# A change to a kernel

A Trainium2 kernel in raw Bass. Each change is traced through the code before it is run; then its result is given, and at the end why.

## The inputs

From the reference program:

~~~python
kernel_name = 'mk_hybrid_d1_jaxref_r8_484a71'
~~~

The reference program's inputs, by name, type and shape:

~~~text
L0_attn_a_x: float32 [4, 256, 512]
L0_attn_a_w_attn: float32 [1536, 512]
L0_attn_a_w_proj: float32 [512, 512]
L0_attn_a_adapter_wte: float32 [10, 512]
L0_attn_a_gating: float32 [1]
L0_attn_b_in_proj_w: float32 [18560, 512]
L0_attn_b_conv_w: float32 [10240, 1, 4]
L0_attn_b_conv_b: float32 [10240]
L0_attn_b_dt_bias: float32 [128]
L0_attn_b_A_log: float32 [128]
L0_attn_b_D: float32 [128]
L0_attn_b_norm_w: float32 [8192]
L0_attn_b_out_w: float32 [512, 8192]
L0_ffn_weight: float32 [512, 512]
L0_ffn_bias: float32 [512]
L0_ffn_centroids: float32 [64, 512]
L0_ffn_assignments: int32 [512]
~~~

## The kernel

This version passes the check below. Parts that the changes do not touch are left out, as marked.

~~~python
from contextlib import ExitStack
import numpy as np
import concourse.bass as bass
from concourse import mybir
F32 = mybir.dt.float32
F32R = mybir.dt.float32r
BF16 = mybir.dt.bfloat16
I32 = mybir.dt.int32
ALU = mybir.AluOpType
ACT = mybir.ActivationFunctionType
AX = mybir.AxisListType
P = 128
B, T, C = 4, 256, 512
ROWS = B * T
NT = ROWS // P
KT = C // P
EPS = 1e-5
MASKED = -1e30
HEADS, HD = 32, 16
SLOT = 32
# ... lines 21 to 23 left out
NCL = 64
THRESHOLD = 0.01
TEMPERATURE = 0.1
# ... lines 27 to 30 left out
BLK = 3 * P
# ... lines 32 to 47 left out
class Shared:
    pass
def build_layernorm(nc, sh, ctx, tag, bank0, n=NT, into=None, banks=2, xn=None):
    ln = Shared()
    ln.n = n
    ln.stats = ctx.enter_context(nc.sbuf_tensor(tag + "_stats", [P, NT, 6], F32))
    ln.mv = ctx.enter_context(nc.sbuf_tensor(tag + "_mv", [P, NT, 2], F32))
    ln.xn = xn
    if xn is None:
        ln.xn = ctx.enter_context(nc.sbuf_tensor(tag + "_xn", [P, 2, C], F32))
    ln.hi, ln.lo = into or [ctx.enter_context(nc.sbuf_tensor(tag + name, [P, KT, n * P], F32R))
                            for name in ("_xnT_hi", "_xnT_lo")]
    ln.bank0 = bank0
    ln.s = {k: sh.sem(f"{tag}_{k}") for k in ("stat", "veps", "rstd", "shift", "xn", "turned", "hi", "lo")}
    def stats_dve(dve, t):
        layernorm_stats(nc, dve, sh.x, t, ln.stats, ln.mv, ln.s, 0)
    def rstd_pool(pool, t):
        layernorm_rstd(pool, t, ln.mv, sh.mhalf, ln.s, 0)
    def normalize_act(act, t):
        act.wait_ge(ln.s["shift"], t + 1)
        at_least(act, ln.s["turned"], t - 1)
        act.activation(ln.xn[:, t % 2, :], sh.x[:, t, :], ACT.Identity, scale=ln.mv[:, t, 1:2],
                       bias=ln.mv[:, t, 0:1]).then_inc(ln.s["xn"], 1)
    def turn_pe(pe, t):
        pe.wait_ge(ln.s["xn"], t + 1)
        at_least(pe, ln.s["lo"], t + 1 - banks)
        for k in range(KT):
            last = pe.transpose(sh.ps[:, ln.bank0 + t % banks, k * P:(k + 1) * P],
                                ln.xn[:, t % 2, k * P:(k + 1) * P], sh.ident[:, :])
        last.then_inc(ln.s["turned"], 1)
    def place(t):
        return slice((t % ln.n) * P, (t % ln.n + 1) * P)
    def psum(t):
        return sh.ps[:, ln.bank0 + t % banks, :].rearrange("p (k c) -> p k c", k=KT)
    def hi_act(act, t):
        act.wait_ge(ln.s["turned"], t + 1)
        act.copy(ln.hi[:, :, place(t)], psum(t)).then_inc(ln.s["hi"], 1)
    def lo_dve(dve, t):
        dve.wait_ge(ln.s["hi"], t + 1)
        dve.tensor_tensor(ln.lo[:, :, place(t)], psum(t), ln.hi[:, :, place(t)].bitcast(F32),
                          ALU.subtract).then_inc(ln.s["lo"], 1)
    ln.stats_dve, ln.rstd_pool, ln.normalize_act = stats_dve, rstd_pool, normalize_act
    ln.turn_pe, ln.hi_act, ln.lo_dve, ln.place = turn_pe, hi_act, lo_dve, place
    return ln
def three_pass(pe, out, lhs, rhs, tiles=KT):
    for k in range(tiles):
        (lh, ll), (rh, rl) = lhs(k), rhs(k)
        pe.matmul(out, lh, rh, start=(k == 0), stop=False)
        pe.matmul(out, lh, rl, start=False, stop=False)
        last = pe.matmul(out, ll, rh, start=False, stop=(k == tiles - 1))
    return last
def build_attention(nc, sh, ins):
    with ExitStack() as ctx:
        def sb(name, shape, dt=F32):
            return ctx.enter_context(nc.sbuf_tensor("att_" + name, shape, dt))
        sem = lambda name: sh.sem("att_" + name)
        ps, x = sh.ps, sh.x
# ... lines 105 to 117 left out
        def isb(name, shape, dt=F32):
            return inner.enter_context(nc.sbuf_tensor("att_" + name, shape, dt))
        with inner:
# ... lines 121 to 123 left out
            NRAW = 4
            wq_raw = isb("w_raw", [P, NRAW, C])
            wq_hi, wq_lo = isb("w_hi", [P, 3, KT, C], F32R), isb("w_lo", [P, 3, KT, C], F32R)
            cos, sin = isb("cos", [P, 2, HD]), isb("sin", [P, 2, HD])
            rows = isb("rows", [P, 2, 2, HEADS, SLOT])
# ... lines 129 to 134 left out
            made, misc = sem("made"), sem("misc_in")
            pool_padded, dve_padded = sem("pool_padded"), sem("dve_padded")
            w_hi_done, w_lo_pool, w_lo_dve = sem("w_hi_done"), sem("w_lo_pool"), sem("w_lo_dve")
            pre_done = sem("pre_done")
            proj, roped, rope_added, v_done = sem("proj"), sem("roped"), sem("rope_added"), sem("v_done")
            turned, turn_out = sem("turned"), sem("turn_out")
# ... lines 141 to 475 left out
        w_raw = sb("wp_raw", [P, 2, C])
        w_hi, w_lo = sb("wp_hi", [P, KT, C], F32R), sb("wp_lo", [P, KT, C], F32R)
# ... lines 478 to 526 left out
        def _(pool):
            def split_w(k):
                pool.wait_ge(wp_in[k], 16)
                pool.tensor_copy(w_hi[:, k, :], w_raw[:, k % 2, :]).then_inc(wp_hi, 1)
                pool.wait_ge(wp_hi, k + 1)
                pool.tensor_tensor(w_lo[:, k, :], w_raw[:, k % 2, :], w_hi[:, k, :].bitcast(F32), ALU.subtract)\
                    .then_inc(wp_lo, 1)
            for i in range(NI):
                pool.wait_ge(exped, i + 1)
                for cols in (slice(0, P), slice(T, BLK)):
                    diag = probs[:, i % 3, :, cols]
                    last = pool.affine_select(out=diag, in_=diag, compare_op=ALU.is_ge, fill=0.0, base=0,
                                              pattern=[[0, 4], [1, P]], channel_multiplier=-1)
# ... lines 540 to 543 left out
        def _(act):
            for i in range(n_steps):
# ... lines 546 to 549 left out
                for stage, t in side.get(i, []):
                    if stage == "a_scores":
                        act.wait_ge(aux_free, first_use[(stage, t)] + 1)
                        act.activation(ea[:, t % 2, :, :], ea[:, t % 2, :, :], ACT.Exp,
                                       scale=4.0 / float(np.sqrt(np.float32(C)))).then_inc(a_exp, 1)
        @block.vector
        def _(dve):
            def bank(n):
                return ps[:, 6 + n % 2, :]
            def run(stage, t):
                n = first_use[(stage, t)]
                dve.wait_ge(aux, n + uses[stage])
                if stage == "m_turn":
                    cols = qT[:, :, t * P:(t + 1) * P]
# ... lines 564 to 699 left out
def build_ffn(nc, sh, ins, tag, out=None):
    with ExitStack() as ctx:
        def sb(name, shape, dt=F32):
            return ctx.enter_context(nc.sbuf_tensor(f"{tag}_{name}", shape, dt))
        sem = lambda name: sh.sem(f"{tag}_{name}")
        ps, x = sh.ps, sh.x
        ln = build_layernorm(nc, sh, ctx, tag + "_ln", 6)
        w_raw = sb("w_raw", [P, KT, C])
        w_hi, w_lo = sb("w_hi", [P, KT, C], F32R), sb("w_lo", [P, KT, C], F32R)
        c_raw = sb("c_raw", [P, KT, P])
        c_hi, c_lo = sb("c_hi", [P, KT, P], F32R), sb("c_lo", [P, KT, P], F32R)
        bias = sb("bias", [P, C])
        assigned, assigned_f = sb("assigned", [NCL, C], I32), sb("assigned_f", [NCL, C])
        cluster_id = sb("cluster_id", [NCL, 1])
        one_hot = sb("one_hot", [NCL, C], BF16)
        logits_T = sb("logits_T", [NCL, ROWS])
        prob = sb("prob", [P, NT, NCL])
        row = sb("row", [P, 4, NT])
        best = sb("best", [P, NCL])
        best_c = sb("best_c", [NCL, 1])
        chosen = sb("chosen", [NCL, P], BF16)
        mask, bias_m = sb("mask", [P, C]), sb("bias_m", [P, C])
        part, bias_hit = sb("part", [P, 2, C]), sb("bias_hit", [P, 2, C])
        w_in, c_in, misc = sem("w_in"), sem("c_in"), sem("misc_in")
        made, w_hi_done, w_lo_done, c_done = sem("made"), sem("w_hi_done"), sem("w_lo_done"), sem("c_done")
        hot, logits, logits_out, turned = sem("hot"), sem("logits"), sem("logits_out"), sem("turned")
        sm, ex, best_T, mask_ps, masked = sem("sm"), sem("exp"), sem("best_T"), sem("mask_ps"), sem("masked")
        dense, dense_read, summed = sem("dense"), sem("dense_read"), sem("summed")
# ... lines 728 to 743 left out
        def _(pool):
            pool.memset(c_raw[:, :, :], 0.0).then_inc(made, 1)
            pool.iota(cluster_id[:, :], pattern=[[0, 1]], base=0, channel_multiplier=1,
                      allow_small_or_imprecise_dtypes=True).then_inc(made, 1)
# ... lines 748 to 785 left out
        def _(dve):
# ... lines 787 to 798 left out
            lg = ps[:, 2, :].rearrange("p (t c) -> p t c", c=NCL)
            def wide(a):
                return a.unsqueeze(2).broadcast_to([P, NT, NCL])
# ... lines 802 to 835 left out
        def _(pe):
            def cluster_logits(half):
                pe.wait_ge(ln.s["lo"], 4 * half + 4)
                if half == 0:
                    pe.wait_ge(c_done, 2)
                cols = slice(half * 512, (half + 1) * 512)
                three_pass(pe, ps[:, half, :], lambda k: (c_hi[:, k, :], c_lo[:, k, :]),
                           lambda k: (ln.hi[:, k, cols], ln.lo[:, k, cols])).then_inc(logits, 1)
            def dense_rows(t):
                if t == 0:
                    pe.wait_ge(w_lo_done, KT)
                if t == 3:
                    pe.wait_ge(logits_out, 2)
                at_least(pe, dense_read, t - 4)
                three_pass(pe, ps[:, BANKS[t % 5], :],
                           lambda k: (ln.hi[:, k, t * P:(t + 1) * P], ln.lo[:, k, t * P:(t + 1) * P]),
                           lambda k: (w_hi[:, k, :], w_lo[:, k, :])).then_inc(dense, 1)
# ... lines 853 to 857 left out
            pe.wait_ge(logits_out, 2)
# ... lines 859 to 861 left out
            last.then_inc(turned, 1)
            for t in range(3):
                dense_rows(t)
            pe.wait_ge(sm, 6)
            pe.transpose(ps[0:NCL, 6, 0:P], best[:, :], sh.ident[:, :]).then_inc(best_T, 1)
            dense_rows(3)
            pe.wait_ge(sm, 10)
            pe.wait_ge(hot, 2)
            pe.matmul(ps[:, 7, :], chosen[:, :], one_hot[:, :], start=True, stop=True).then_inc(mask_ps, 1)
            for t in range(4, NT):
                dense_rows(t)
LEAD = 5
NEXT = [(kind, k) for k in range(1, PAIRS + 1) for kind in "xg"] + [("b", 0), ("c", 0)]
CONVS = [it for it in NEXT if it[0] != "g"]
RAW = 3
WCOLS = len(CONVS) * (MK + 1) + PAIRS
AUX = ([("out", 0, i) for i in range(2)] + [("cb", b) for b in range(B)] + [("out", 0, i) for i in (2, 3)]
       + [("x", 0, h) for h in range(2)] + [("var", h) for h in range(2)]
       + [(kind, k, i) for k in range(1, PAIRS) for kind, n in (("out", 4), ("x", 2)) for i in range(n)])
# ... lines 881 to 885 left out
def stream_order():
    tile = {"g": lambda g, k: g * PAIRS + k, "x": lambda g, k: NXT + g * PAIRS + k,
            "b": lambda g, k: 2 * NXT + g, "c": lambda g, k: 2 * NXT + MG + g}
    order = [2 * NXT + 2 * MG, tile["b"](0, 0), tile["c"](0, 0), tile["x"](0, 0), tile["g"](0, 0)]
    for g in range(MG):
        for kind, k in NEXT:
            gg, kk = (g + 1, 0) if kind in "bc" or k == PAIRS else (g, k)
# ... lines 893 to 898 stand in the diff
            return ctx.enter_context(nc.sbuf_tensor("mix_" + name, shape, dt))
        sem = lambda name: sh.sem("mix_" + name)
        ps, x = sh.ps, sh.x
        w_stream, wo_stream = ins["w_in_stream"], ins["w_out_T"]
        cum_rows = nc.dram_tensor("cum_rows", (MH, ROWS), F32, kind="Internal").ap()
        xnT_hi = sb("xnT_hi", [P, KT, ROWS], F32R)
        xnT_lo = sb("xnT_lo", [P, KT, ROWS], F32R)
# ... lines 906 to 910 left out
        w_raw = sb("w_raw", [P, RAW, KT * P])
        w_hi, w_lo = sb("w_hi", [P, 2, KT, P], F32R), sb("w_lo", [P, 2, KT, P], F32R)
        w_arrived, projected = [sem(f"w_arrived{n}") for n in range(RAW)], sem("projected")
        w_hi_done, w_lo_done = sem("w_hi_done"), sem("w_lo_done")
        wo_raw = sb("wo_raw", [P, 2, C])
        wo_hi, wo_lo = sb("wo_hi", [P, 4, C], F32R), sb("wo_lo", [P, 4, C], F32R)
# ... lines 917 to 919 left out
        bT, cT = sb("bT", [P, ROWS]), sb("cT", [P, ROWS])
        spread = sb("spread", [P, 2, B, BLK])
        cb = sb("cb", [P, B, BLK])
        decay = sb("decay", [P, 2, B, BLK])
        xT = sb("xT", [P, 2, ROWS])
        x_dt = sb("x_dt", [P, NT, P])
        gated = sb("gated", [P, 2, ROWS])
        g_hi, g_lo = sb("g_hi", [P, 4, ROWS], F32R), sb("g_lo", [P, 4, ROWS], F32R)
        square = sb("square", [P, ROWS])
# ... lines 929 to 932 left out
        u = sb("u", [P, NT, C])
# ... lines 934 to 939 left out
        exped, selected, mixed, y_done = sem("exped"), sem("selected"), sem("mixed"), sem("y_done")
        aux, aux_free, u_read = sem("aux"), sem("aux_free"), sem("u_read")
        y_skip, y_gated, g_hi_done, g_lo_done = sem("y_skip"), sem("y_gated"), sem("g_hi_done"), sem("g_lo_done")
        squared, summed = sem("squared"), sem("squares_summed")
# ... lines 944 to 951 stand in the diff
        head, shifts = sb("head", [MH, 3]), sb("shifts", [MH, 4])
        z, e, poly, dt = (wide(u[:, :, :], "t c", n) for n in range(4))
        e2, factor, da = (wide(decay[:, :, :, :], "a b c", n) for n in range(3))
        cum, ones = squares, wide(spread[:, :, :, :], "a b c", 0)
        dt_in, c_in, dt_split = sem("dt_in"), sem("c_in"), sem("dt_split")
# ... lines 957 to 959 left out
        DT_READY, CUM_READY = 5, 8
        DT_BANKS = (6, 7, 4, 5)
        block = ctx.enter_context(nc.Block())
# ... lines 963 to 969 left out
            return 2 * (NEXT.index(item) % 2)
        def gate_in(last, k):
            if last and k >= PAIRS - 2:
                return PAIRS - 1 if k == PAIRS - 1 else None
# ... lines 974 to 979 stand in the diff
                return LEAD_AUX + AUX_FIRST.index(use)
            return LEAD_AUX + len(AUX_FIRST) - len(AUX) + len(AUX) * g + AUX.index(use)
        TAIL = n_aux(MG, AUX[0]) - 2
        def slots_free(g, k):
# ... lines 984 to 989 left out
        def over_groups(engine, body):
            body(0, True, False)
            with engine.Fori(1, MG - 1) as g:
# ... lines 993 to 998 left out
        def _(sp):
            def load_w(n, at):
                at_least(sp, w_lo_done, n - RAW)
                sp.dma_start(w_raw[:, at % RAW, :], w_stream[bass.ds(n, 1), :, :]).then_inc(w_arrived[at % RAW], 16)
            def load_wo(g, k):
                at_least(sp, wo_lo_done, PAIRS * g + k - 1)
                sp.dma_start(wo_raw[:, k % 2, :], wo_stream[bass.ds(PAIRS * g + k, 1), :, :])\
                    .then_inc(wo_arrived[k % 2], 16)
            def load_spread(g, k, a):
                head = GHEADS * g + 2 * k + a
                at_least(sp, exped, head - 1)
                row = cum_rows[bass.ds(head, 1), :].broadcast_to([P, ROWS]).rearrange("p (b t) -> p b t", t=T)
                sp.dma_start(spread[:, a, :, 0:T], row).then_inc(spread_in[a], 16)
# ... lines 1012 to 1027 left out
                    if more:
                        load_spread(g, k + 1, 1)
                for dg, j in w[2 * PAIRS:]:
                    load_w(LEAD + len(NEXT) * (g + dg) + j, LEAD + j)
            def store_cum(half):
# ... lines 1033 to 1038 stand in the diff
            sp.dma_start(lead_w[:, :], ins["lead_w"]).then_inc(c_in, 16)
            for n in range(1, RAW + 1):
                sp.dma_start(w_raw[:, n % RAW, :], w_stream[n, :, :]).then_inc(w_arrived[n % RAW], 16)
            sp.dma_start(consts[:, :, :], ins["consts"]).then_inc(c_in, 16)
            sp.dma_start(norm_w[:, :, :], ins["norm_w"]).then_inc(c_in, 16)
            load_w(RAW + 1, RAW + 1)
            load_w(RAW + 2, RAW + 2)
            store_cum(0)
            load_w(RAW + 3, RAW + 3)
            store_cum(1)
            sp.wait_ge(cum_stored, 32)
            over_groups(sp, body)
# ... lines 1051 to 1057 stand in the diff
                one = ones1[:, 0:1].unsqueeze(2).broadcast_to([P, KT, P])
                pool.tensor_tensor(w_hi[:, at % 2, :, :], raw, one, ALU.mult).then_inc(w_hi_done, 1)
                pool.wait_ge(w_hi_done, n)
                pool.tensor_tensor(w_lo[:, at % 2, :, :], raw, w_hi[:, at % 2, :, :].bitcast(F32),
                                   ALU.subtract).then_inc(w_lo_done, 1)
            def raw_uses(at):
                return at // RAW + (1 if at % RAW else 0)
            def split_ahead(g, dg, j):
                split_w(LEAD + len(NEXT) * (g + dg) + j, LEAD + j, len(NEXT) // RAW * (g + dg) + raw_uses(LEAD + j))
            def wo_low(g, k):
                pool.wait_ge(wo_hi_done, PAIRS * g + k + 1)
                pool.tensor_tensor(wo_lo[:, k % 4, :], wo_raw[:, k % 2, :], wo_hi[:, k % 4, :].bitcast(F32),
                                   ALU.subtract).then_inc(wo_lo_done, 1)
            def gate_pair(g, k):
                pair = PAIRS * g + k
                for half in range(2):
                    cols = slice(half * 512, (half + 1) * 512)
                    pool.wait_ge(silu_g, 2 * pair + half + 1)
                    pool.wait_ge(y_skip, 2 * pair + half + 1)
                    pool.tensor_tensor(gated[:, k % 2, cols], xT[:, k % 2, cols], gated[:, k % 2, cols], ALU.mult)\
                        .then_inc(y_gated, 1)
                for half in range(2):
                    cols = slice(half * 512, (half + 1) * 512)
                    pool.wait_ge(g_hi_done, 2 * pair + half + 1)
                    pool.tensor_tensor(g_lo[:, k % 4, cols], gated[:, k % 2, cols],
                                       g_hi[:, k % 4, cols].bitcast(F32), ALU.subtract).then_inc(g_lo_done, 1)
            def add_square(g, k):
                if k:
                    pool.wait_ge(squared, PAIRS * g + k + 1)
                    pool.tensor_tensor(squares[:, :], squares[:, :], square[:, :], ALU.add).then_inc(summed, 1)
# ... lines 1088 to 1091 left out
            def causal(g, k, a):
                for b in range(B):
                    blocks = spread[:, a, b, :].rearrange("p (i c) -> p i c", c=P)
                    last = pool.affine_select(out=blocks[:, 0::2, :], in_=blocks[:, 0:2, :], compare_op=ALU.is_ge,
                                              fill=MASKED, base=0, pattern=[[0, 2], [1, P]], channel_multiplier=-1)
                last.then_inc(selected, 1)
            def body(g, first, last):
# ... lines 1099 to 1103 left out
                for k in range(PAIRS):
# ... lines 1105 to 1110 left out
                    elif not first:
# ... lines 1112 to 1125 left out
                        causal(g, k + 1, 1)
                for dg, j in w[2 * PAIRS:]:
                    split_ahead(g, dg, j)
            def add_linear(half):
# ... lines 1130 to 1149 stand in the diff
            for n in range(4, LEAD + 2):
                split_w(n, n, raw_uses(n))
            over_groups(pool, body)
            add_square(MG - 1, PAIRS - 1)
            group_rstd(MG - 1, TAIL + 4 + 2)
# ... lines 1155 to 1161 stand in the diff
                act.wait_ge(convolved, 6 * (n_cv + 1))
                act.activation(dst, dst, ACT.Silu).then_inc(silu_x, 1)
            def silu_gate(n_prod, dst):
                for half in range(2):
                    act.wait_ge(projected, 2 * (n_prod - 1) + half + 1)
# ... lines 1167 to 1170 left out
            def exps(g, k, a, batches):
# ... lines 1172 to 1175 left out
                for b in batches:
                    act.activation(decay[:, a, b, 0:T], spread[:, a, b, 0:T], ACT.Exp,
                                   bias=cur_ncum[:, 2 * b, hc:hc + 1])
                    last = act.activation(decay[:, a, b, T:BLK], spread[:, a, b, T:BLK], ACT.Exp,
                                          bias=cur_ncum[:, 2 * b + 1, hc:hc + 1])
                if batches[-1] == B - 1:
                    last.then_inc(exped, 1)
            def scale_wo(g, k, first):
# ... lines 1184 to 1188 left out
                act.activation(raw, raw, ACT.Identity, scale=cur_norm[:, k:k + 1]).then_inc(wo_scaled, 1)
                act.wait_ge(wo_scaled, n)
                act.activation(wo_hi[:, k % 4, :], raw, ACT.Identity).then_inc(wo_hi_done, 1)
            def high(g, k, first):
                if not (first and k < 4):
                    act.wait_ge(aux, slots_free(g, k))
                for half in range(2):
                    cols = slice(half * 512, (half + 1) * 512)
                    act.wait_ge(y_gated, 2 * (PAIRS * g + k) + half + 1)
                    act.activation(g_hi[:, k % 4, cols], gated[:, k % 2, cols], ACT.Identity).then_inc(g_hi_done, 1)
            def square_pair(g, k, first):
                act.wait_ge(y_gated, 2 * (PAIRS * g + k + 1))
                if k == 0:
                    if not first:
                        act.wait_ge(aux, n_aux(g, ("var", 1)) + 1)
                    act.activation(squares[:, :], gated[:, k % 2, :], ACT.Square).then_inc(squared, 1)
                else:
                    at_least(act, summed, (PAIRS - 1) * g + k - 1)
                    act.activation(square[:, :], gated[:, k % 2, :], ACT.Square).then_inc(squared, 1)
            def load_exp():
                act.activation(table[:, :], ones1[:, :], ACT.Exp)
            def body(g, first, last):
                act.wait_ge(cur_ready, g + 1)
                for k in range(PAIRS):
                    has_next = not (last and k == PAIRS - 1)
                    buf = (k + 1) % 2
                    if has_next:
                        w, bias = cur_conv(("x", k + 1))
# ... lines 1217 to 1242 left out
                if not last:
                    for kind, dst in (("b", bT), ("c", cT)):
                        w, bias = cur_conv((kind, 0))
                        for half in range(2):
                            tap0(n_product(g, (kind, 0)), dst, w, bias, half, bank_of((kind, 0)))
                    for kind, dst in (("b", bT), ("c", cT)):
                        silu_conv(n_conv(g, (kind, 0)), dst[:, :])
                    load_exp()
            def dt_exponential(half):
                cols = slice(half * 512, (half + 1) * 512)
                act.wait_ge(dt_proj, half + 1)
                act.activation(e[:, cols], ps[:, 4 + half, :], ACT.Abs, bias=head[:, 0:1]).then_inc(dt_abs, 1)
                act.activation(z[:, cols], ps[:, 4 + half, :], ACT.Relu, bias=head[:, 0:1]).then_inc(dt_abs, 1)
                act.wait_ge(dt_abs, 2 * half + 2)
                act.activation(e[:, cols], e[:, cols], ACT.Exp, scale=-1.0).then_inc(dt_exp, 1)
                act.wait_ge(dt_exp, half + 1)
                act.activation(e2[:, cols], e[:, cols], ACT.Square).then_inc(dt_factor, 1)
            def dt_factors(half):
                cols = slice(half * 512, (half + 1) * 512)
                for n, (scale, _, _) in enumerate(SOFTPLUS):
# ... lines 1263 to 1265 left out
                    act.activation(factor[:, (n % 2) * 512:(n % 2 + 1) * 512], e[:, cols], ACT.Square, scale=scale,
                                   bias=shifts[:, n:n + 1]).then_inc(dt_factor, 1)
            def dt_to_rows(n):
                half, which = n // 2, n % 2
                act.wait_ge(dt_turned, n + 1)
                dst, scale = ((dt_rows, 1.0), (ncum_rows, -1.0))[which]
# ... lines 1272 to 1280 stand in the diff
                if t == 7:
                    dt_exponential(0)
                mln.hi_act(act, t)
                if t == 2:
                    act.wait_ge(c_in, 5 * 16)
                    act.activation(head[:, 2:3], head[:, 1:2], ACT.Exp).then_inc(rate_done, 1)
# ... lines 1287 to 1290 left out
            for n, dst in ((1, bT), (2, cT), (3, xT[:, 0, :])):
# ... lines 1292 to 1296 left out
            for n, dst in ((1, bT[:, :]), (2, cT[:, :]), (3, xT[:, 0, :])):
                silu_conv(n - 1, dst)
            silu_gate(4, gated[:, 0, :])
# ... lines 1300 to 1302 left out
        def _(dve):
            def conv_taps(n_cv, dst, w, half, bank=0):
                dve.wait_ge(tapped, 2 * n_cv + half + 1)
                d = dst[:, half * 512:(half + 1) * 512].rearrange("p (b t) -> p b t", t=T)
                src = ps[:, bank + half, :].rearrange("p (b t) -> p b t", t=T)
                for shift in range(1, MK):
# ... lines 1309 to 1311 left out
                    dve.scalar_tensor_tensor(out=d[:, :, shift:T], in0=src[:, :, 0:T - shift],
                                             scalar=w[:, MK - 1 - shift:MK - shift], in1=d[:, :, shift:T],
                                             op0=ALU.mult, op1=ALU.add).then_inc(convolved, 1)
            def scale_x(before, first_head):
                for half in range(2):
                    dve.wait_ge(aux, before + half + 1)
                    dtb = dt_rows[:, 4 * half:4 * half + 4, bass.ds(first_head, 2)]
                    dve.tensor_tensor(x_dt[:, 4 * half:4 * half + 4, :].rearrange("p t (h c) -> p t h c", c=MP),
                                      aux_bank(half).rearrange("p (t h c) -> p t h c", t=4, c=MP),
                                      dtb.unsqueeze(3).broadcast_to([P, 4, 2, MP]), ALU.mult).then_inc(aux_free, 1)
# ... lines 1322 to 1324 left out
            def mix(g, k, a):
                head = GHEADS * g + 2 * k + a
                dve.wait_ge(exped, head + 1)
                dve.tensor_tensor(decay[:, a, :, :], decay[:, a, :, :], cb[:, :, :], ALU.mult).then_inc(mixed, 1)
            def take_cb(g, batches):
                for b in batches:
                    dve.wait_ge(aux, n_aux(g, ("cb", b)) + 1)
                    dve.tensor_copy(cb[:, b, :], aux_of(("cb", b))[:, 0:BLK]).then_inc(aux_free, 1)
# ... lines 1333 to 1359 left out
            def body(g, first, last):
# ... lines 1361 to 1368 left out
                for k in range(PAIRS):
# ... lines 1370 to 1389 left out
                    if k == 0:
                        dve.wait_ge(aux_free, n_aux(g, ("cb", B - 1)) + 1)
# ... lines 1392 to 1395 left out
                    for half in range(2):
                        dve.wait_ge(y_done, 2 * pair + half + 1)
                        cols = slice(half * 512, (half + 1) * 512)
                        dve.scalar_tensor_tensor(out=xT[:, k % 2, cols], in0=xT[:, k % 2, cols],
                                                 scalar=cur[:, d_col:d_col + 1], in1=ps[:, 4 + half, :],
                                                 op0=ALU.mult, op1=ALU.add).then_inc(y_skip, 1)
                if not last:
                    for kind, dst in (("b", bT), ("c", cT)):
                        for half in range(2):
                            conv_taps(n_conv(g, (kind, 0)), dst, cur_w((kind, 0)), half, bank_of((kind, 0)))
                        if kind == "b":
                            scale_x(n_aux(g, ("x", PAIRS - 1, 0)), GHEADS * g + GHEADS)
            def dt_and_sums(half):
                cols = slice(half * 512, (half + 1) * 512)
                base, done = CUM_READY * half, 5 * half
                dve.wait_ge(dt_factor, done + 1)
                for n, (_, _, rest) in enumerate(SOFTPLUS):
                    dve.wait_ge(dt_factor, done + n + 2)
                    if n:
                        dve.wait_ge(dt_step, base + n)
                    dve.scalar_tensor_tensor(out=poly[:, cols], in0=factor[:, (n % 2) * 512:(n % 2 + 1) * 512],
                                             scalar=rest, in1=poly[:, cols] if n else e2[:, cols],
                                             op0=ALU.add, op1=ALU.mult).then_inc(dt_step, 1)
                dve.wait_ge(dt_step, base + 4)
                dve.wait_ge(dt_sum, half + 1)
                dve.scalar_tensor_tensor(out=dt[:, cols], in0=poly[:, cols], scalar=-1.0, in1=z[:, cols],
                                         op0=ALU.mult, op1=ALU.add).then_inc(dt_step, 1)
                dve.wait_ge(dt_step, base + DT_READY)
                dve.wait_ge(rate_done, 1)
                dve.tensor_scalar(da[:, cols], dt[:, cols], head[:, 2:3], -1.0, ALU.mult, ALU.mult).then_inc(dt_step, 1)
                dve.wait_ge(dt_step, base + 6)
                dve.wait_ge(ones_made, 2)
                for b in (2 * half, 2 * half + 1):
# ... lines 1429 to 1440 stand in the diff
                for half in range(2):
                    conv_taps(n - 1, dst, lead_w[:, (n - 1) * MK:n * MK], half, 2 if n == 2 else 0)
            dve.wait_ge(dt_out, 4)
            scale_x(0, 0)
# ... lines 1445 to 1457 left out
        def _(pe):
            readers = [None, None]
            def product(n, at, reader, halves=(0, 1)):
                pe.wait_ge(w_lo_done, n)
                if 0 in halves:
                    readers.append(reader)
                before = readers[-3]
                if 1 in halves:
                    readers.pop(0)
                kind, count = before or ("none", 0)
                for half in halves:
                    if kind == "conv":
                        pe.wait_ge(convolved, 6 * count + 3 * half + 3)
                    if kind == "gate":
                        pe.wait_ge(silu_g, 2 * count + half + 1)
                    cols = slice(half * 512, (half + 1) * 512)
                    three_pass(pe, ps[:, 2 * ((at + 1) % 2) + half, :],
                               lambda k: (w_hi[:, at % 2, k, :], w_lo[:, at % 2, k, :]),
                               lambda k: (xnT_hi[:, k, cols], xnT_lo[:, k, cols])).then_inc(projected, 1)
# ... lines 1477 to 1479 left out
            def turn_x(uses, conv, buf):
                pe.wait_ge(silu_x, conv + 1)
# ... lines 1482 to 1488 left out
            def out_rows(uses, pairs, s0, t, wait):
# ... lines 1490 to 1493 left out
                cols = slice(t * P, (t + 1) * P)
# ... lines 1495 to 1573 left out
            def dt_product(half):
                pe.wait_ge(dt_split, 2)
                pe.wait_ge(mln.s["lo"], 4 * half + 4)
                cols = slice(half * 512, (half + 1) * 512)
                three_pass(pe, ps[:, 4 + half, :], lambda k: (dt_hi[:, k, :], dt_lo[:, k, :]),
                           lambda k: (xnT_hi[:, k, cols], xnT_lo[:, k, cols])).then_inc(dt_proj, 1)
            def turn_dt(n):
                half, which = n // 2, n % 2
                pe.wait_ge(dt_step, CUM_READY * half + (DT_READY, CUM_READY)[which])
                src = (dt, cum)[which]
                for j in range(4):
                    t = 4 * half + j
# ... lines 1586 to 1601 stand in the diff
            product(4, 4, ("gate", 0))
            pe.wait_ge(dt_out, 4)
            turn_x(0, 2, 0)
            over_groups(pe, body)
# ... lines 1606 to 1609 left out
def build(nc, ins, out):
    with ExitStack() as ctx:
        sh = Shared()
        sh.enter = ctx.enter_context
        sh.held = []
        def sem(name):
            sh.held.append(nc.alloc_semaphore(name=name))
            return sh.held[-1]
        sh.sem = sem
        sb = lambda name, shape, dt=F32: ctx.enter_context(nc.sbuf_tensor(name, shape, dt))
        sh.ps = ctx.enter_context(nc.psum_tensor("ps", [P, 8, 512], F32))
        sh.x = sb("x", [P, NT, C])
        sh.ident, sh.ident16 = sb("ident", [P, P]), sb("ident16", [P, P], BF16)
        sh.zeros = sb("zeros", [P, P], BF16)
# ... lines 1624 to 1630 stand in the diff
            sh.held = []
            nc.all_engine_barrier()
def rope_tables():
    theta = (1.0 / np.float32(10000.0) ** (np.arange(0, HD, 2, dtype=np.float32) / np.float32(HD))).astype(np.float32)
    angle = np.outer(np.arange(T, dtype=np.float32), theta).astype(np.float32)
    angle = np.concatenate([angle, angle], axis=-1)
    place = lambda a: np.ascontiguousarray(a.astype(np.float32).reshape(2, P, HD).transpose(1, 0, 2))
    return place(np.cos(angle)), place(np.sin(angle))
def mixer_arrays(a):
    tiles = a["L0_attn_b_in_proj_w"].reshape(-1, P, KT, P).transpose(0, 3, 2, 1)
    taps = a["L0_attn_b_conv_w"].reshape(-1, P, MK)
    bias = a["L0_attn_b_conv_b"].reshape(-1, P)
# ... lines 1643 to 1645 left out
    columns = lambda tiles_: np.concatenate([taps[t] for t in tiles_] + [bias[t][:, None] for t in tiles_], axis=1)
    skip = np.repeat(a["L0_attn_b_D"].reshape(MG, PAIRS, 2), MP, axis=2)
    consts = np.zeros((MG, P, WCOLS), np.float32)
# ... lines 1649 to 1653 left out
    return {
        "w_in_stream": tiles[order].reshape(len(order), P, KT * P),
        "w_out_T": a["L0_attn_b_out_w"].T.reshape(NXT, P, C),
# ... lines 1657 to 1662 left out
def kernel(**inputs):
# ... lines 1664 to 1681 left out
    ins, given = {}, {}
    for name, v in arrays.items():
        v = np.ascontiguousarray(v)
        given["in_" + name] = v
        ins[name] = nc.dram_tensor("in_" + name, v.shape, mybir.dt.from_np(v.dtype), kind="ExternalInput").ap()
# ... lines 1687 to 1690 left out
~~~

## The check

Each version is built for the chip and then run in the instruction-level simulator with its race detector on. The run must end, and the outputs must be finite and agree with the reference within bounds. A version can fail by a data race, a semaphore race, a deadlock, NaN or inf, wrong values, a read of memory that it has not written, or a refusal by the build. The simulator fills memory that was never written with NaN and refuses most reads of bytes that still belong to an earlier tile. The race detector takes semaphore waits and drains, with what follows from them, as order. Queue order serves between TensorE's matmuls and transposes, except in the row-tile case below; on another engine it does not order a compute instruction's write after an earlier compute instruction's read, whatever the distance. It also counts as data races, when nothing orders them, two engines on one PSUM bank and 32-partition quadrant, reads included; two matmuls from different row tiles of one tiling mode into one bank and quadrant; and two Pool instructions in which different Q7 cores both read or both write the same 16 partitions, the cores being counted from each operand's start partition. A wait on an engine's compute instruction covers its earlier compute instructions. Most reads of SBUF or PSUM bytes last written under another tensor's name are refused, padding included.

## Change 1, to the kernel above

~~~diff
--- before.py
+++ after.py
@@ -893,6 +893,169 @@
             if gg < MG:
                 order.append(tile[kind](gg, kk))
     return order
+SOFTMAX_STEPS = 10
+DENSE = 1 + 3 * KT
+DENSE_BANKS = (3, 4, 5, 0, 1, 2, 3, 5)
+def first_layer(nc, sh, ins, m, ln):
+    f = Shared()
+    ps, x = sh.ps, sh.x
+    sem = lambda name: sh.sem("ffn1_" + name)
+    w_in, c_in, assigned_in, bias_in = sem("w_in"), sem("c_in"), sem("assigned_in"), sem("bias_in")
+    made, w_hi_done, w_lo_done, c_done = sem("made"), sem("w_hi_done"), sem("w_lo_done"), sem("c_done")
+    hot, logits, logits_out, turned = sem("hot"), sem("logits"), sem("logits_out"), sem("turned")
+    sm, ex, best_T, mask_ps, masked = sem("softmax"), sem("exp"), sem("best_T"), sem("mask_ps"), sem("masked")
+    dense, dense_read = sem("dense"), sem("dense_read")
+    x_even, x_odd = sem("x_even"), sem("x_odd")
+    bias_done = sem("bias_done")
+    def loads(sp):
+        sp.wait_ge(made, 1)
+        sp.dma_start(m.c_raw[:, :, 0:NCL], ins["centroids_T"]).then_inc(c_in, 16)
+        sp.dma_start(m.w_raw, ins["w_ffn_T"].rearrange("(k p) n -> p k n", p=P)).then_inc(w_in, 16)
+        sp.dma_start(m.bias[:, :], ins["ffn_bias"].partition_broadcast(2)).then_inc(bias_in, 16)
+        sp.dma_start(m.assigned[:, :], ins["assignments"].partition_broadcast(NCL)).then_inc(assigned_in, 16)
+    def make(pool):
+        pool.memset(m.c_raw, 0.0).then_inc(made, 1)
+        pool.iota(m.cluster_id[:, :], pattern=[[0, 1]], base=0, channel_multiplier=1,
+                  allow_small_or_imprecise_dtypes=True).then_inc(made, 1)
+        pool.memset(m.ones_raw, 1.0).then_inc(bias_done, 1)
+    def c_low(pool):
+        pool.wait_ge(c_done, 1)
+        pool.tensor_tensor(m.c_lo, m.c_raw, m.c_hi.bitcast(F32), ALU.subtract).then_inc(c_done, 1)
+    def w_low(pool, k):
+        pool.wait_ge(w_hi_done, k + 1)
+        pool.tensor_tensor(m.w_lo[:, k, :], m.w_raw[:, k, :], m.w_hi[:, k, :].bitcast(F32), ALU.subtract)\
+            .then_inc(w_lo_done, 1)
+    def split_bias(pool, part):
+        if part == 0:
+            pool.wait_ge(bias_done, 1)
+            pool.tensor_copy(m.two_ones, m.ones_raw).then_inc(bias_done, 1)
+            pool.wait_ge(bias_in, 16)
+            pool.tensor_copy(m.bias_high, m.bias[:, :]).then_inc(bias_done, 1)
+        elif part == 1:
+            pool.wait_ge(bias_done, 3)
+            pool.tensor_tensor(m.bias_low[:, :], m.bias[:, :], m.bias_high.bitcast(F32), ALU.subtract)\
+                .then_inc(bias_done, 1)
+            pool.wait_ge(bias_done, 4)
+            pool.affine_select(out=m.bias[:, :], in_=m.bias_high.bitcast(F32), compare_op=ALU.is_ge, fill=0.0,
+                               base=0, pattern=[[0, C]], channel_multiplier=-1).then_inc(bias_done, 1)
+        else:
+            pool.affine_select(out=m.bias_low[:, :], in_=m.bias_low[:, :], compare_op=ALU.is_ge, fill=0.0,
+                               base=-1, pattern=[[0, C]], channel_multiplier=1).then_inc(bias_done, 1)
+            pool.wait_ge(bias_done, 6)
+            pool.tensor_tensor(m.bias_parts, m.bias[:, :], m.bias_low[:, :], ALU.add).then_inc(bias_done, 1)
+    def one_hot(pool):
+        pool.wait_ge(assigned_in, 16)
+        pool.wait_ge(made, 2)
+        pool.tensor_copy(m.assigned_f, m.assigned[:, :]).then_inc(hot, 1)
+        pool.wait_ge(hot, 1)
+        pool.tensor_scalar(m.one_hot[:, :], m.assigned_f, m.cluster_id[:, 0:1], None, ALU.is_equal).then_inc(hot, 1)
+    def add_part(engine, t):
+        engine.wait_ge(dense_read, t + 1)
+        engine.tensor_tensor(x[:, t, :], x[:, t, :], m.part[:, t % 4, :], ALU.add)\
+              .then_inc(x_odd if t % 2 else x_even, 1)
+    def wait_x(engine, t):
+        engine.wait_ge(x_odd if t % 2 else x_even, t // 2 + 1)
+    def rows_act(act):
+        ln.normalize_act(act, 0)
+        for t in range(NT):
+            if t + 1 < NT:
+                ln.normalize_act(act, t + 1)
+            ln.hi_act(act, t)
+            if t == 1:
+                act.wait_ge(c_in, 16)
+                act.copy(m.c_hi, m.c_raw).then_inc(c_done, 1)
+            if t >= NT - KT:
+                act.wait_ge(w_in, 16)
+                act.copy(m.w_hi[:, t - NT + KT, :], m.w_raw[:, t - NT + KT, :]).then_inc(w_hi_done, 1)
+        for half in range(2):
+            act.wait_ge(logits, half + 1)
+            act.copy(m.logits_T[:, half * 512:(half + 1) * 512], ps[0:NCL, half, :]).then_inc(logits_out, 1)
+        act.wait_ge(sm, 2)
+        act.activation(m.prob, m.prob, ACT.Exp, scale=1.0 / TEMPERATURE).then_inc(ex, 1)
+    def rows_dve(dve):
+        for t in range(3):
+            ln.stats_dve(dve, t)
+        for t in range(NT):
+            if t + 3 < NT:
+                ln.stats_dve(dve, t + 3)
+            ln.lo_dve(dve, t)
+    def find_mask(dve):
+        lg = ps[:, 2, :].rearrange("p (t c) -> p t c", c=NCL)
+        def wide(a):
+            return a.unsqueeze(2).broadcast_to([P, NT, NCL])
+        row, prob = m.row, m.prob
+        dve.wait_ge(turned, 1)
+        dve.tensor_reduce(row[:, 0, :], lg, AX.X, ALU.max).then_inc(sm, 1)
+        dve.wait_ge(sm, 1)
+        dve.tensor_tensor(prob, lg, wide(row[:, 0, :]), ALU.subtract).then_inc(sm, 1)
+        dve.wait_ge(ex, 1)
+        dve.tensor_reduce(row[:, 1, :], prob, AX.X, ALU.add).then_inc(sm, 1)
+        dve.wait_ge(sm, 3)
+        dve.reciprocal(row[:, 2, :], row[:, 1, :]).then_inc(sm, 1)
+        dve.wait_ge(sm, 4)
+        dve.tensor_tensor(prob, prob, wide(row[:, 2, :]), ALU.mult).then_inc(sm, 1)
+        dve.wait_ge(sm, 5)
+        dve.tensor_reduce(m.best[:, :], prob.rearrange("p t c -> p c t"), AX.X, ALU.max).then_inc(sm, 1)
+        dve.tensor_reduce(row[:, 0, :], prob, AX.X, ALU.max).then_inc(sm, 1)
+        dve.wait_ge(sm, 7)
+        dve.tensor_scalar(row[:, 3, :], row[:, 0, :], THRESHOLD, None, ALU.is_gt).then_inc(sm, 1)
+        dve.wait_ge(best_T, 1)
+        dve.tensor_reduce(m.best_c[:, :], ps[0:NCL, 6, 0:P], AX.X, ALU.max).then_inc(sm, 1)
+        dve.wait_ge(sm, SOFTMAX_STEPS - 1)
+        dve.tensor_scalar(m.chosen[:, :], sh.zeros[0:NCL, :], m.best_c[:, 0:1], THRESHOLD, ALU.add, ALU.is_gt)\
+            .then_inc(sm, 1)
+        dve.wait_ge(mask_ps, 1)
+        dve.tensor_copy(m.mask, ps[:, 7, :]).then_inc(masked, 1)
+        dve.wait_ge(masked, 1)
+    def take_dense(dve, t):
+        dve.wait_ge(dense, t + 1)
+        if t >= 4:
+            wait_x(dve, t - 4)
+        dve.scalar_tensor_tensor(out=m.part[:, t % 4, :], in0=ps[:, DENSE_BANKS[t], :], scalar=m.row[:, 3, t:t + 1],
+                                 in1=m.mask, op0=ALU.mult, op1=ALU.mult).then_inc(dense_read, 1)
+    def cluster_logits(pe, half):
+        pe.wait_ge(ln.s["lo"], 4 * half + 4)
+        if half == 0:
+            pe.wait_ge(c_done, 2)
+        cols = slice(half * 512, (half + 1) * 512)
+        three_pass(pe, ps[:, half, :], lambda k: (m.c_hi[:, k, :], m.c_lo[:, k, :]),
+                   lambda k: (ln.hi[:, k, cols], ln.lo[:, k, cols])).then_inc(logits, 1)
+    def turn_logits(pe):
+        pe.wait_ge(logits_out, 2)
+        for t in range(NT):
+            last = pe.transpose(ps[:, 2, t * NCL:(t + 1) * NCL], m.logits_T[:, t * P:(t + 1) * P],
+                                sh.ident[0:NCL, 0:NCL])
+        last.then_inc(turned, 1)
+    def dense_rows(pe, t):
+        if t == 0:
+            pe.wait_ge(w_lo_done, KT)
+            pe.wait_ge(bias_done, 7)
+        if DENSE_BANKS[t] == 2:
+            pe.wait_ge(sm, 2)
+        before = [u for u in range(t) if DENSE_BANKS[u] == DENSE_BANKS[t]]
+        if before:
+            pe.wait_ge(dense_read, before[-1] + 1)
+        bank, rows = ps[:, DENSE_BANKS[t], :], ln.place(t)
+        pe.matmul(bank, m.two_ones, m.bias_parts, start=True, stop=False)
+        for n in range(1, DENSE):
+            k, kind = (n - 1) // 3, (n - 1) % 3
+            last = pe.matmul(bank, (ln.lo if kind == 2 else ln.hi)[:, k, rows],
+                             (m.w_lo if kind == 1 else m.w_hi)[:, k, :], start=False, stop=(n == DENSE - 1))
+        last.then_inc(dense, 1)
+    def turn_best(pe):
+        pe.wait_ge(sm, 6)
+        pe.transpose(ps[0:NCL, 6, 0:P], m.best[:, :], sh.ident[:, :]).then_inc(best_T, 1)
+    def spread_mask(pe):
+        pe.wait_ge(sm, SOFTMAX_STEPS)
+        pe.wait_ge(hot, 2)
+        pe.matmul(ps[:, 7, :], m.chosen[:, :], m.one_hot[:, :], start=True, stop=True).then_inc(mask_ps, 1)
+    def mask_out(pe):
+        pe.wait_ge(masked, 1)
+    f.loads, f.make, f.c_low, f.w_low, f.split_bias, f.one_hot = loads, make, c_low, w_low, split_bias, one_hot
+    f.add_part, f.wait_x, f.rows_act, f.rows_dve, f.find_mask = add_part, wait_x, rows_act, rows_dve, find_mask
+    f.take_dense, f.cluster_logits, f.turn_logits, f.dense_rows = take_dense, cluster_logits, turn_logits, dense_rows
+    f.turn_best, f.spread_mask, f.mask_out = turn_best, spread_mask, mask_out
+    return f
 def build_mixer(nc, sh, ins):
     with ExitStack() as ctx:
         def sb(name, shape, dt=F32):
@@ -944,8 +1107,27 @@
         rstd_done = sem("rstd_done")
         flat = lambda ap, letters: ap.rearrange(f"p {letters} -> p ({letters})")
         wide = lambda ap, letters, n: flat(ap, letters)[:, n * ROWS:(n + 1) * ROWS]
-        mln = build_layernorm(nc, sh, ctx, "mln", 6, into=(xnT_hi, xnT_lo),
-                              xn=square[:, :].rearrange("p (s c) -> p s c", c=C))
+        xn = square[:, :].rearrange("p (s c) -> p s c", c=C)
+        fln = build_layernorm(nc, sh, ctx, "ffn1_ln", 6, into=(xnT_hi, xnT_lo), xn=xn)
+        m = Shared()
+        m.w_raw = flat(decay[:, :, :, :], "a b c")[:, 0:KT * C].rearrange("p (k c) -> p k c", c=C)
+        m.w_hi, m.w_lo = wo_hi[:, :, :], wo_lo[:, :, :]
+        tile_of = lambda ap: ap.rearrange("p (k c) -> p k c", c=P)
+        m.c_raw = tile_of(gated[:, 1, 512:1024])
+        m.c_hi, m.c_lo = tile_of(g_hi[:, 1, 0:512]), tile_of(g_lo[:, 1, 0:512])
+        m.bias, m.bias_low = sb("ffn_bias", [2, C]), sb("ffn_bias_low", [2, C])
+        m.bias_high, m.bias_parts = g_hi[0:2, 2, 0:C], g_hi[0:2, 2, C:2 * C]
+        m.ones_raw, m.two_ones = sb("ffn_ones", [2, P])[:, :], g_lo[0:2, 2, 0:P]
+        m.assigned, m.one_hot = sb("ffn_assigned", [NCL, C], I32), sb("ffn_one_hot", [NCL, C], BF16)
+        m.assigned_f, m.cluster_id = bT[0:NCL, 0:C], sb("ffn_cluster_id", [NCL, 1])
+        m.logits_T = cT[0:NCL, :]
+        m.prob = flat(cb[:, :, :], "b c")[:, 0:NT * NCL].rearrange("p (t c) -> p t c", c=NCL)
+        m.row, m.best, m.best_c = sb("ffn_row", [P, 4, NT]), sb("ffn_best", [P, NCL]), sb("ffn_best_c", [NCL, 1])
+        m.chosen = sb("ffn_chosen", [NCL, P], BF16)
+        m.mask = xT[:, 0, 0:C]
+        m.part = flat(gated[:, :, :], "s t").rearrange("p (s c) -> p s c", c=C)
+        f = first_layer(nc, sh, ins, m, fln)
+        mln = build_layernorm(nc, sh, ctx, "mln", 6, into=(xnT_hi, xnT_lo), xn=xn)
         dt_raw = x_dt[:, 0:KT, :]
         dt_hi = g_hi[:, 0, 0:KT * P].rearrange("p (k c) -> p k c", c=P)
         dt_lo = g_lo[:, 0, 0:KT * P].rearrange("p (k c) -> p k c", c=P)
@@ -974,6 +1156,7 @@
             return k + 1
         def items(last):
             return NEXT[:2 * (PAIRS - 1)] if last else NEXT
+        LATE = (1, 1)
         LEAD_AUX = 2
         def n_aux(g, use):
             if isinstance(g, int) and g == 0:
@@ -1033,6 +1216,7 @@
                 cols = slice(half * 512, (half + 1) * 512)
                 sp.wait_ge(dt_step, CUM_READY * (half + 1))
                 sp.dma_start(cum_rows[:, cols], cum[:, cols]).then_inc(cum_stored, 16)
+            f.loads(sp)
             sp.dma_start(flat(dt_raw, "k c"), w_stream[0, :, :]).then_inc(dt_in, 16)
             sp.dma_start(head[:, 0:1], ins["dt_bias"].unsqueeze(1)).then_inc(c_in, 16)
             sp.dma_start(head[:, 1:2], ins["A_log"].unsqueeze(1)).then_inc(c_in, 16)
@@ -1051,7 +1235,9 @@
         @block.gpsimd
         def _(pool):
             def split_w(n, at, uses):
-                if not (isinstance(n, int) and n < 3):
+                if isinstance(n, int) and n == LATE[0] + 2:
+                    pool.wait_ge(projected, 3)
+                elif not (isinstance(n, int) and n < 3):
                     pool.wait_ge(projected, 2 * (n - 2))
                 pool.wait_ge(w_arrived[at % RAW], 16 * uses)
                 raw = w_raw[:, at % RAW, :].rearrange("p (k c) -> p k c", c=P)
@@ -1130,20 +1316,31 @@
                 cols = slice(half * 512, (half + 1) * 512)
                 pool.wait_ge(dt_exp, half + 1)
                 pool.tensor_tensor(z[:, cols], z[:, cols], e[:, cols], ALU.add).then_inc(dt_sum, 1)
+            f.make(pool)
+            for t in range(4):
+                fln.rstd_pool(pool, t)
+            f.c_low(pool)
+            for part in range(3):
+                fln.rstd_pool(pool, 4 + part)
+                f.split_bias(pool, part)
+            fln.rstd_pool(pool, 7)
+            for k in range(KT):
+                f.w_low(pool, k)
+            f.one_hot(pool)
             pool.memset(ones1[:, :], 1.0).then_inc(ones_made, 1)
             for n, (_, shift, _) in enumerate(SOFTPLUS):
                 pool.memset(shifts[:, n:n + 1], shift).then_inc(shifts_made, 1)
             pool.memset(ones[:, 0:T], 1.0).then_inc(ones_made, 1)
-            for t in range(3):
-                mln.rstd_pool(pool, t)
             pool.wait_ge(dt_split, 1)
             pool.tensor_tensor(dt_lo, dt_raw, dt_hi.bitcast(F32), ALU.subtract).then_inc(dt_split, 1)
-            mln.rstd_pool(pool, 3)
             pool.wait_ge(ones_made, 2)
             split_w(1, 1, raw_uses(1))
-            for t in range(4, NT):
+            split_w(2, 2, raw_uses(2))
+            f.add_part(pool, 0)
+            for t in range(NT):
                 mln.rstd_pool(pool, t)
-            split_w(2, 2, raw_uses(2))
+                if t % 2 and t + 1 < NT:
+                    f.add_part(pool, t + 1)
             add_linear(0)
             split_w(3, 3, raw_uses(3))
             add_linear(1)
@@ -1155,7 +1352,8 @@
         @block.scalar
         def _(act):
             def tap0(n_prod, dst, w, bias, half, bank=0):
-                act.wait_ge(projected, 2 * (n_prod - 1) + half + 1)
+                late = isinstance(n_prod, int) and (n_prod, half) == LATE
+                act.wait_ge(projected, 3 if late else 2 * (n_prod - 1) + half + 1)
                 act.activation(dst[:, half * 512:(half + 1) * 512], ps[:, bank + half, :], ACT.Identity,
                                scale=w, bias=bias).then_inc(tapped, 1)
             def silu_conv(n_cv, dst):
@@ -1272,9 +1470,10 @@
                 act.activation(dst[:, 4 * half:4 * half + 4, :],
                                ps[:, DT_BANKS[n], :].rearrange("p (t h) -> p t h", h=MH), ACT.Identity,
                                scale=scale).then_inc(dt_out, 1)
-            mln.normalize_act(act, 0)
+            f.rows_act(act)
             act.wait_ge(dt_in, 16)
             act.copy(dt_hi, dt_raw).then_inc(dt_split, 1)
+            mln.normalize_act(act, 0)
             for t in range(NT):
                 if t + 1 < NT:
                     mln.normalize_act(act, t + 1)
@@ -1429,12 +1628,18 @@
                     tb = slice(b * T, (b + 1) * T)
                     dve.tensor_tensor_scan(cum[:, tb], ones[:, 0:T], da[:, tb], 0.0, ALU.mult, ALU.add)\
                        .then_inc(dt_step, 1)
-            for t in range(3):
-                mln.stats_dve(dve, t)
-            for t in range(NT):
-                if t + 3 < NT:
-                    mln.stats_dve(dve, t + 3)
-                mln.lo_dve(dve, t)
+            f.rows_dve(dve)
+            f.find_mask(dve)
+            for t in range(NT + 3):
+                if t < NT:
+                    f.take_dense(dve, t)
+                    if t % 2:
+                        f.add_part(dve, t)
+                if 1 <= t <= NT:
+                    f.wait_x(dve, t - 1)
+                    mln.stats_dve(dve, t - 1)
+                if t >= 3:
+                    mln.lo_dve(dve, t - 3)
             for half in range(2):
                 dt_and_sums(half)
             for n, dst in ((1, bT), (2, cT), (3, xT[:, 0, :])):
@@ -1586,16 +1791,35 @@
                     last = pe.transpose(ps[:, DT_BANKS[n], j * P:(j + 1) * P], src[:, t * P:(t + 1) * P],
                                         sh.ident[:, :])
                 last.then_inc(dt_turned, 1)
-            for t in range(5):
+            for t in range(NT):
+                fln.turn_pe(pe, t)
+                if t == 5:
+                    f.cluster_logits(pe, 0)
+            f.cluster_logits(pe, 1)
+            f.turn_logits(pe)
+            f.dense_rows(pe, 0)
+            f.dense_rows(pe, 1)
+            f.turn_best(pe)
+            f.dense_rows(pe, 2)
+            f.spread_mask(pe)
+            for t in range(3, 6):
+                f.dense_rows(pe, t)
+            f.mask_out(pe)
+            mln.turn_pe(pe, 0)
+            f.dense_rows(pe, 6)
+            mln.turn_pe(pe, 1)
+            f.dense_rows(pe, 7)
+            for t in range(2, 5):
                 mln.turn_pe(pe, t)
             dt_product(0)
             mln.turn_pe(pe, 5)
+            product(1, 1, ("conv", 0), (0,))
             mln.turn_pe(pe, 6)
-            product(1, 1, ("conv", 0), (0,))
+            product(2, 2, ("conv", 1), (0,))
             mln.turn_pe(pe, 7)
             dt_product(1)
             product(1, 1, ("conv", 0), (1,))
-            product(2, 2, ("conv", 1))
+            product(2, 2, ("conv", 1), (1,))
             product(3, 3, ("conv", 2))
             for n in range(4):
                 turn_dt(n)
@@ -1624,7 +1848,7 @@
         sh.mask_qk = sb("mask_qk", [P, P], BF16)
         sh.mhalf = sb("minus_half", [P, 1])
         sh.x_arrived = [sh.sem(f"x_arrived{t}") for t in range(NT)]
-        phases = ((build_attention, ()), (build_ffn, ("ffn1",)), (build_mixer, ()), (build_ffn, ("ffn2", out)))
+        phases = ((build_attention, ()), (build_mixer, ()), (build_ffn, ("ffn2", out)))
         for phase, args in phases:
             phase(nc, sh, ins, *args)
             nc.clear_and_free_semaphores(sh.held)
~~~

### Trace

1. The diff, in order.
 - `first_layer` is new: ffn1's loads, splits, softmax mask, dense product and residual add, with about 22 semaphores.
 - `fln` and `mln` share `xnT_hi/lo` and `xn` (`square`). The `m.*` views lie in `decay`, `wo_hi/lo`, `gated`, `g_hi/lo`, `bT`, `cT`, `cb`, `xT`, plus new small tensors.
 - `LATE = (1, 1)` changes the waits in `split_w` and `tap0`.
 - SP gets `f.loads`. Pool gets make, splits, `one_hot` and even `add_part`, and `split_w(2)` moves up. ACT gets `f.rows_act`. DVE gets `rows_dve`, `find_mask` and a merged loop.
 - PE gets the ffn1 work on banks 0-7 and a split `product(2)`.
 - The separate ffn1 phase goes.

2. Space. The new tensors add 2 KiB each for `bias`, `bias_low` and `assigned`, 1 KiB for `one_hot`, 512 B for ones, 256 B each for `best` and `chosen`, 128 B for `row`, 256 B for the extra statistics and a few bytes of scalars: roughly 8.2 KiB. Printed mixer tensors in KiB: x 16, xnT 32, w_raw 6, w_hi/lo 8, wo_raw 4, wo_hi/lo 16, bT/cT 8, spread 12, cb 6, decay 12, xT 8, x_dt 4, gated 8, g_hi/lo 32, square 4, u 16, together 192. The rest (`squares`, `dt_rows`, `ncum_rows`, `consts`) is declared in left-out lines, so the total cannot be formed. The Trainium skill's SBUF page gives 224 KiB active and about 208 usable after the software-DGE scratch; whether this build reserves that scratch is not printed. This stays a residual risk.

3. Overlaps among the views. `c_hi` is `g_hi` slot 1, `bias_high` and `bias_parts` are the two halves of slot 2, `dt_hi` is slot 0: disjoint. `c_lo` is `g_lo` slot 1, `two_ones` slot 2, `dt_lo` slot 0: disjoint. `part` slot 3 is `gated[:, 1, 512:1024]`, the same bytes as `c_raw`. It is first written by `take_dense(3)`; PE had `pe.wait_ge(c_done, 2)` before the logits, so `c_raw` has no reader left. `w_raw` is `decay` columns 0:2048, and `e2` and `factor` overwrite them from `t == 7` of the mln loop. PE passed `w_lo_done` 4 before dense 0, and ACT reaches that line only after mln turns. Closed. Every view stays under its own tensor's name.

4. Bias counts: ones 1, `two_ones` 2, high 3, low 4 (after wait 3), select into `m.bias` 5 (after wait 4, which covers its earlier reader), select on low 6, wait 6, sum 7. PE waits 7. Select one keeps `-p >= 0`, row 0; select two keeps `p - 1 >= 0`, row 1. Two rows of ones therefore add high + low. `DENSE` is 13; n = 12 is k 3, kind 2, and carries stop. The three kinds are hi·w_hi, hi·w_lo and lo·w_hi, as in `three_pass`.

5. Softmax counts: max 1, subtract 2, sum 3, reciprocal 4, multiply 5, best 6, row max 7, threshold 8, best_c 9, chosen 10. `sm, 6`, `SOFTMAX_STEPS - 1` and `SOFTMAX_STEPS` agree. `row[:, 3]` (8) is covered by the wait for 9. The mask copy is waited by `dve.wait_ge(masked, 1)`.

6. PSUM. Logits use banks 0 and 1, turned logits bank 2. Dense 0, 1, 2 take 3, 4, 5. Dense 3 and 4 take 0 and 1 after `logits_out` 2. Dense 5 takes bank 2 after `sm` 2, the last reader of `lg`. Dense 6 takes bank 3 after `dense_read` 1, dense 7 bank 5 after `dense_read` 3. `turn_best` uses bank 6 after fln `lo` 8; mln turn 0 reuses it after `sm` 10, mln turn 1 uses bank 7 after `masked` 1.

7. Do the later products overwrite unread dense rows? mln turn 4 needs `lo` 3. `dt_product(0)` needs `lo` 4, which is `lo(3)` at DVE t = 6, after `take_dense(6)`; banks 4 and 0 are free. Turn 6 needs `lo` 5, `lo(4)` at DVE t = 7, after `take_dense(7)`; so `product(2, half 0)` may write bank 2. Bank 5 (`dt_product(1)`), bank 1 and bank 3 come after `lo` 8. Closed.

8. Is `xnT` overwritten under the dense reads? mln `hi(0)` waits for turn 0, after dense 0 to 5. `hi(1)` follows turn 1, after dense 6. `hi(2)` onward follows dense 7. The skill's TensorE page says matmuls complete in program order, so `turned` on the later transpose covers them. `xn` slot 0: ACT passed fln `turned` 8 in `hi_act(7)` before mln `normalize_act(0)`.

9. Residual. Pool handles even t, DVE odd t, on separate semaphores. First trips on DVE: take 0; take 1, add 1, wait x 0, stats 0; take 2, wait x 1, stats 1; take 3, add 3, wait x 2, stats 2, lo 0. Pool: add 0, rstd 0, rstd 1, add 2. Add 2 needs stats 1 and `dense_read` 3, both earlier. Middle trip t = 5: `take_dense(5)` reuses part slot 1 after `x_odd` 1; wait x 4 needs Pool's add 4, after rstd 3, after stats 3 at t = 4. Last: wait x 7 at t = 8 needs `x_odd` 4, added at t = 7. No cycle in the printed waits.

10. Can PE and ACT close a cycle? ACT runs n0, n1, h0, n2, h1. `lo(0)` at DVE t = 3 needs h0, which needs n1 and stats 1, done. `lo(1)` at t = 4 needs turn 1, behind dense 6, needing only `dense_read` 1. `lo(2)` needs turn 2, behind dense 7, needing `dense_read` 3. Pool reaches add 0 after `dt_split` 1, which ACT gives after `sm` 2; `sm` 2 needs only the turned logits. `one_hot` precedes this on Pool, so `hot` 2 arrives. The bodies of `layernorm_stats` and `layernorm_rstd` are left out.

11. Split products. `projected`: (1,0) is 1, (2,0) is 2, (1,1) is 3, (2,1) is 4. `tap0` for (1,1) waits 3, for (2,0) 3, for (2,1) 4. `split_w(3)` rewrites slot 1 after 3, when product 1 has finished; `split_w(4)` waits 4. `readers`: [N,N,A], [N,N,A,B], then pops to [N,A,B] and [A,B]. All four `before` values are None; product 3 gets A and product 4 gets B. That is right for banks 0/1 and 2/3.

12. Other reuse: `bT` is written by `tap0(1)` after product 1, which needs Pool's `w_lo_done` 1, issued after `one_hot`. `cT` and `xT[:, 0]` follow later products, themselves behind mln `lo`. `wo_hi` is rewritten by ACT only after it has passed mln's turns, behind dense 7. `load_w(4)` waits `w_lo_done` 1 and SP's earlier loads need only `made`.

13. Weighing. No race, count error or cycle was found. The riskiest new access is mln's `hi` copy over `xnT_hi`, closed by `act.wait_ge(ln.s["turned"], t + 1)` behind the dense matmuls. The unseen space total and left-out layernorm waits remain. The forecast is a pass.

Verdict before the run: it passes the check (chance of passing: 83 in 100).

### Result

The version passed the check. It also gave the right result on a Trainium2 chip.

## Why change 1 passed

A near version failed with a data race:

~~~text
PsumBankConflict: PSUM bank conflict (core 0): PE WRITE(ps) and the earlier DVE READ(ps) both use PSUM bank 4, partitions 0-31, and nothing orders them: the earlier instruction is DVE instruction #375 and engine PE is only synchronized with DVE instructions through #374.
[cut]
~~~

From that version to this one:

~~~diff
--- before.py
+++ after.py
@@ -896,5 +896,5 @@
 SOFTMAX_STEPS = 10
 DENSE = 1 + 3 * KT
-DENSE_BANKS = (3, 4, 5, 0, 1, 2, 3, 4)
+DENSE_BANKS = (3, 4, 5, 0, 1, 2, 3, 5)
 def first_layer(nc, sh, ins, m, ln):
     f = Shared()
~~~

The easiest break is `dt_product(0)` writing PSUM bank 4 while DVE still reads a dense result. It waits `mln.s["lo"]` to 4. That count is `lo_dve(3)`, issued at t = 6 of the merged DVE loop, one trip before `take_dense(7)`. So every dense row before 7 has been read, but not row 7.

`DENSE_BANKS = (3, 4, 5, 0, 1, 2, 3, 5)` puts dense 7 in bank 5. Its write waits `dense_read` 3, the read of dense 2. The next writer of bank 5 is `dt_product(1)`, which waits `lo` 8, after `take_dense(7)` on DVE. Bank 4's last dense reader, `take_dense(1)`, lies before `lo` 4.

The near tuple ended in 4. The message names a PE write and DVE read #375 on bank 4, with PE ordered only through #374. Likely these are `dt_product(0)`, `take_dense(7)` and `lo_dve(3)`. The check states the rule that two engines on one bank and quadrant need order. The Trainium skill's PSUM page says the same collision raises an error on trn2 and can spoil reads.

The trace in hindsight. The forecast was right. Step 7 decided it: it placed `lo(3)` at DVE t = 6, after `take_dense(6)`, and put bank 5's next writer behind `lo` 8; with step 6's dense 7 in bank 5, that is the protection. Step 13 ranked the `xnT_hi` overwrite first instead of this bank choice.

Step 2 is false in "roughly 8.2 KiB": the listed tensors make 8,576 bytes plus two 4-byte columns, about 8.4 KiB.

The pass settles for this build the space total step 2 could not form and, for the check, the left-out `layernorm_stats` and `layernorm_rstd` bodies of step 10. The chip's right result is separate evidence.

To carry over. When a phase is merged so that its last PSUM readers overlap the next phase's first products, check for each bank that the next writer's semaphore count comes after the last read in the reader's own loop, as with `lo` 4 against `take_dense(7)`.
